# A change to a kernel

A Trainium2 kernel in raw Bass. Each change is traced through the code before it is run; then its result is given, and at the end why.

## The inputs

The reference program's inputs, by name, type and shape:

~~~text
x: float32 [8, 64, 256]
ctx_1024: float32 [8, 1601, 256]
L0_xattn_W_kv: float32 [256, 512]
L0_xattn_W_q: float32 [256, 256]
L0_xattn_W_proj: float32 [256, 256]
L0_xattn_b_proj: float32 [256]
L0_attn_Wq: float32 [256, 256]
L0_attn_bq: float32 [256]
L0_attn_Wk: float32 [256, 256]
L0_attn_bk: float32 [256]
L0_attn_Wv: float32 [256, 256]
L0_attn_bv: float32 [256]
L0_attn_Wo: float32 [256, 256]
L0_attn_bo: float32 [256]
L0_attn_layerscale: float32 [256]
L0_ffn_Wg: float32 [256, 1]
L0_ffn_Wq: float32 [256, 256]
L0_ffn_Wk: float32 [256, 256]
L0_ffn_Wv: float32 [256, 256]
L0_ffn_Wo: float32 [256, 256]
~~~

## The kernel

This version passes the check below. Parts that the changes do not touch are left out, as marked.

~~~python
import math
from contextlib import ExitStack
import concourse.bass as bass
from concourse import mybir
import numpy as np
LAG = 3
AHEAD = 4
K_AT = [0, 1, 2, 3]
AHEAD_AT = [23, 24, 25, 25]
A_AT = [5 + k // 2 for k in range(32)]
V_AT = [(3, 3), (4, 4), (5, 5), (5, 5), (6, 6)] + [(k, k + 1) for k in range(7, 23, 2)]
V_FIRST = 6
Q_AT, M_AT, T_AT = 2, 22, 24
CTX_AT = [6, 6, 12, 18]
LATE_FIRST = True
LO_AT = [0, 1, 3, 4, 5, 11, 17, 23, 24, 25]
def schedule(prepare=True, ahead=True):
    chunks = [(mh, c) for mh in range(2) for c in range(4)]
    steps, split = [], []
    def project(s):
        split.append(("D",) + s)
        return [s]
    def rests():
        out, split[:] = list(split), []
        return out
    for i in range(26):
        late = rests()
        units = [("A", u) for u, at in enumerate(A_AT) if at == i] if prepare else []
        steps += [("S", i)] + ([("R", i - 1)] if i > 0 else [])
        if prepare:
            steps += [("Q",)] if i == Q_AT else []
            steps += [("M",)] if i == M_AT else []
            for k, at in enumerate(K_AT):
                if at == i:
                    steps += project(("K",) + chunks[AHEAD + k] + (False,))
            if LATE_FIRST:
                steps += late
                late = []
            for kt, at in enumerate(V_AT):
                if i in at:
                    steps += [("W", kt)] if at[0] == i else []
                    if at[1] == i:
                        steps += late + project(("V", kt))
                        late = []
            steps += units[:len(units) // 2]
        steps += late
        for k, at in enumerate(AHEAD_AT):
            if ahead and at == i:
                steps += project(("K",) + chunks[k] + (True,))
        if i >= LAG:
            steps.append(("P", i - LAG))
        steps += units[len(units) // 2:]
        if prepare:
            steps += [("T",)] if i == T_AT else []
    steps.append(("R", 25))
    for i in range(26 - LAG, 26):
        steps += [("P", i)] + rests()
    steps.append(("E",))
    return steps
def preparation():
    chunks = [(mh, c) for mh in range(2) for c in range(4)]
    steps, late = [("G", 0), ("G", 1)], []
    for s in [("K",) + c + (False,) for c in chunks] + [("V", v) for v in range(V_FIRST)]:
        steps += ([("W", s[1])] if s[0] == "V" else []) + [s] + late
        late = [("D",) + s]
    steps += late + [("Q",)]
    more = [m for v in range(V_FIRST, 13) for m in (("W", v), ("V", v), ("D", "V", v))]
    more += [m for c in chunks[:AHEAD] for m in (("K",) + c + (True,), ("D", "K") + c + (True,))]
    for u in range(32):
        steps.append(("A", u))
        steps += more[len(more) * u // 32:len(more) * (u + 1) // 32]
    return steps + [("M",), ("T",)]
def perceiver_layer(nc, x, ctxT, w_kv, w_q, w_proj, vecs, w_attn, w_ffn, consts, ms_rows, out):
    f32, f16, bf16 = mybir.dt.float32, mybir.dt.float16, mybir.dt.bfloat16
    ALU, ACT, AX = mybir.AluOpType, mybir.ActivationFunctionType, mybir.AxisListType
    B, NQ, D = 8, 64, 256
    NK = ctxT.shape[3]
    H, DH = 16, 16
    HP = H // 2
    KT = -(-NK // 128)
    HALVES = 2 * KT
    EDGE = [0, 401, 801, 1201, 1601]
    UW = 401
    G_SP = 3
    UNITS = 4 * HP
    PJ_USES = 8 + KT
    NT = 4
    WS = 64.0
    MS = 4096.0
    EXP_SCALE = DH ** -0.5 / (WS * WS)
    EXP_SHIFT = 8.0
    DVE_LO = LO_AT
    POOL_LO = HALVES - len(DVE_LO)
    KD = 12
    EPS = 1e-5
    def knum(kt):
        return min(128, NK - 128 * kt)
    ctx = ExitStack()
    with ctx:
        def sb(name, shape, dt=f32):
            return ctx.enter_context(nc.sbuf_tensor(name, shape, dt))
        def sem(name):
            return ctx.enter_context(nc.semaphore(name))
        KsF = [sb(f"k_stack{i}", [128, HP * NK], f16) for i in range(2)]
        Ks = [k[:, :].rearrange("p (g k) -> p g k", g=HP) for k in KsF]
        ctx32 = [sb(f"ctx{i}", [128, 2, NK]) for i in range(2)]
        ctx_loF = [sb(f"ctx_lo{i}", [128, 2 * NK], f16) for i in range(2)]
        ctx_lo = [c[:, :].rearrange("p (c k) -> p c k", c=2) for c in ctx_loF]
        KhF, KlF = sb("k_hi", [128, 2 * NK], f16), sb("k_lo", [128, 2 * NK], f16)
        Kh, Kl = (k[:, :].rearrange("p (c k) -> p c k", c=2) for k in (KhF, KlF))
        VsF = [sb(f"v_stack{i}", [128, KT * HP * 65], f16) for i in range(2)]
        Vs = [v[:, :].rearrange("p (t g n) -> p t g n", t=KT, g=HP) for v in VsF]
        P32 = sb("probs", [128, 4, 512])
        Plo = sb("probs_lo", [128, 4, 512], f16)
        Qall = sb("q_stack_all", [128, HP, 2, B * NQ], f16)
        Qcur = [sb(f"q_stack{i}", [98, HP, 2, NQ], f16) for i in range(2)]
        attn_out = sb("attn_out", [128, B, 128])
        Wkv = sb("w_kv_hi", [128, 2, 2 * D], f16)
        Wkv_lo = sb("w_kv_lo", [128, 2, 2 * D], f16)
        CN = sb("consts_sb", [128, consts.shape[1]])
        ident = CN[:, 0:128]
        blk = CN[:, 128:256]
        id64 = CN[:, 256:320]
        low64 = CN[:, 320:384]
        hmask = CN[:, 384:392]
        hm2 = CN[:, 392:394]
        qmask = CN[:, 394:396]
        ident16 = sb("ident16", [128, 128], f16)
        x_sb = sb("x_rows", [128, NT, D])
        m2 = sb("unit_max", [128, HP, 4])
        mneg = sb("neg_max", [128, HP])
        mm = sb("neg_max_hilo", [128, HP, 2], f16)
        rsum = sb("rsum", [128, HP])
        vlo_part = sb("vlo_part", [128, HP, 32])
        osum = sb("osum", [128, HP, DH])
        stats = sb("stats", [128, 2 * NT, 6])
        mv = sb("mean_var", [128, 2 * NT, 2])
# ... lines 138 to 145 left out
        def words(buf, at, shape):
            if len(buf.shape) > 2:
                names = " ".join("abc"[:len(buf.shape) - 1])
                flat = buf[(slice(None),) * len(buf.shape)].rearrange(f"p {names} -> p ({names})")
            else:
                flat = buf[:, :]
            if buf.dtype != f32:
                flat = flat.bitcast(f32)
            v = flat[:, at:at + math.prod(shape)]
            if len(shape) == 2:
                return v.rearrange("p (a b) -> p a b", a=shape[0])
            if len(shape) == 3:
                return v.rearrange("p (a b c) -> p a b c", a=shape[0], b=shape[1])
            if len(shape) == 4:
                return v.rearrange("p (a b c d) -> p a b c d", a=shape[0], b=shape[1], c=shape[2])
            return v
        wkv32 = words(KsF[1], 0, [2, 2 * D])
        q_hi, q_lo = (KsF[1][:, at:at + 4 * B * NQ].rearrange("p (m h n) -> p m h n", m=2, h=2)
# ... lines 164 to 167 left out
        OT = words(KsF[0], 0, [2, B, NQ])
# ... lines 169 to 189 left out
        kblk = [words(KsF[1], 0, [8, NT * 128]), Qall[:, :, :, :].rearrange("p g h n -> p (g h n)").bitcast(f32)
                .rearrange("p (h n) -> p h n", h=8)]
        s3 = [words(VsF[0], 1024 * t, [H, NQ]) if t < 3 else words(VsF[1], 0, [H, NQ]) for t in range(NT)]
        pT = [words(VsF[1], 1024 + 1024 * t, [8, 128]) if t < 2 else words(P32, 1024 * (t - 2), [8, 128])
              for t in range(NT)]
        pT_lo = [Plo[:, 2 * t:2 * t + 2, :].rearrange("p a (g n) -> p (a g) n", g=4) if t < 2 else
                 KhF[:, 1024 * (t - 2):1024 * (t - 1)]
                 .rearrange("p (g n) -> p g n", g=8) for t in range(NT)]
        v3 = [(ctx_loF[0] if b < 6 else KlF)[:, 528 * (b % 6):528 * (b % 6) + 528]
              .rearrange("p (g n) -> p g n", g=8) for b in range(B)]
        max3x = [sb(f"max3_{t}", [128, H]) for t in range(NT)]
# ... lines 201 to 214 left out
        def reader(name):
            stem, _, rest = name.partition("_")
            n = [int(r) for r in rest.split("_")] if rest else []
            at = {"x1": lambda: (x1_ready, n[0] + 1), "xT1": lambda: (xT_dve, 1), "yT1": lambda: (xT_dve, 2),
                  "v": lambda: (v2_ready, n[0] + 1), "qT1": lambda: (qkT_dve, 1), "kT1": lambda: (qkT_dve, 2),
# ... lines 220 to 223 left out
            if stem in at:
                return at[stem]()
            if name == "k3_0":
                return kblk_act, 8
            if name == "k3_1":
                return kblk_dve, 8
            own = [u for u in uses if uses.index(u) % 8 == uses.index(name) % 8 and u in plain]
            return bank_free[uses.index(name) % 8], own.index(name) + 1
        plain = ["ot0", "ot1", "xT0", "yT0", "qT0", "kT0", "oT0", "q3_0", "q3_1", "zT0"] + [f"qk_{t}" for t in range(NT)]
        def done_by(stem, k):
            return reader(f"{stem}{k}")
        def use_bank(name):
            return ring[uses.index(name) % 8]
        bank = [ctx.enter_context(nc.psum_tensor(f"bank{i}", [128, 512], f32)) for i in range(2)]
        acc2 = ctx.enter_context(nc.psum_tensor("acc_banks", [128, 2, 512], f32))
        ab2 = ctx.enter_context(nc.psum_tensor("max_banks", [128, 2, 512], f32))
        pjb = [ctx.enter_context(nc.psum_tensor(f"pj{i}", [128, 512], f32)) for i in range(2)]
# ... lines 241 to 245 left out
        fills, xb_ready, q_sp, q_pool = sem("fills"), sem("xb_ready"), sem("q_rows_sp"), sem("q_rows_pool")
        ms_ready = sem("ms_rows_ready")
        ln_step, ln_rstd, xn_ready = sem("ln_step"), sem("ln_rstd"), sem("xn_ready")
        id16_ready, xnT_ps, xnT_ready = sem("id16_ready"), sem("xnT_ps"), sem("xnT_ready")
        q_ps, qh_ready, ql_ready = sem("q_ps"), sem("qh_ready"), sem("ql_ready")
        pj_ready, hi_done, pj_free = sem("pj_ready"), sem("hi_done"), sem("pj_free")
        a_ready, a_free = sem("a_ready"), sem("a_free")
        mm_step, mm_ready, mt_ready, m_rows = sem("mm_step"), sem("mm_ready"), sem("mt_ready"), sem("m_rows")
        qcur_ready, ks_ready = sem("qcur_ready"), [sem(f"ks_ready{i}") for i in range(2)]
        st_ready, exp_done, pv_done = sem("st_ready"), sem("exp_done"), sem("pv_done")
        lo_dve, lo_pool = sem("lo_dve"), sem("lo_pool")
        epi_step, vlo_copied, acc_free = sem("epi_step"), sem("vlo_copied"), sem("acc_free")
        attn_ready, tail_ps = sem("attn_ready"), sem("tail_ps")
        bank_free = [sem(f"bank_free{i}") for i in range(8)]
        ld_vec, ld_tw, x1_free = sem("ld_vec"), sem("ld_tail_weights"), sem("x1_free")
        ot_ready, x1_ready, x1b_ready = sem("ot_ready"), sem("x1_ready"), sem("x1b_ready")
        ve_ready, rstd_ready, xln_ready = sem("var_eps_ready"), sem("rstd_ready"), sem("xln_ready")
        xT_act, xT_dve, qkn_ready, v2_ready = sem("xT_act"), sem("xT_dve"), sem("qkn_ready"), sem("v2_ready")
        qkT_act, qkT_dve, sg_ready, aT_ready = sem("qkT_act"), sem("qkT_dve"), sem("sg_ready"), sem("aT_ready")
        aT_zero, oT_act, oT_dve, x2_ready = sem("aT_zero"), sem("oT_act"), sem("oT_dve"), sem("x2_ready")
        logit_ready, ge_ready, diag_ready = sem("logit_ready"), sem("ge_ready"), sem("diag_ready")
        q3_ready, kblk_act, kblk_dve = sem("q3_ready"), sem("kblk_act"), sem("kblk_dve")
        v3hi_ready, v3_ready, v3_ones = sem("v3hi_ready"), sem("v3_ready"), sem("v3_ones")
        s3_max, s3_sub, p3_ready = sem("s3_max"), sem("s3_sub"), sem("p3_ready")
        pT_ready, pTlo_ready, vlo3_ready, o3_ready = sem("pT_ready"), sem("pTlo_ready"), sem("vlo3_ready"), sem("o3_ready")
        zT_act, zT_dve, res_ready, stored = sem("zT_act"), sem("zT_dve"), sem("res_ready"), sem("stored")
        twice_ready = sem("twice_ready")
        dve_step, negm_ready = sem("dve_step"), sem("negm_ready")
        steady, first = schedule(), preparation()
        before_last, last_phase = schedule(ahead=False), schedule(prepare=False, ahead=False)
        def walk(engine, step):
            def run(steps, b, n, j):
                for s in steps:
                    ahead = s[-1] is True
                    step(s[:4] if s[0] == "D" else s[:3], b, n + 1 if ahead else n, j, j if ahead else 1 - j)
            run(first, -1, 0, 1)
            with engine.Fori(0, 3) as t:
                for j in range(2):
                    run(steady, 2 * t + j, 2 * t + j + 1, j)
            run(before_last, 6, 7, 0)
            run(last_phase, 7, None, 1)
        pj_order = [q[:3] for q in first if q[0] in ("K", "V") and q[-1] is not True]
        def pj_of(s, n, nb):
            idx = pj_order.index(s)
            return PJ_USES * n + idx, pjb[(PJ_USES * nb + idx) % 2]
        def probs_rest(eng, b, i, j, done):
            kn, g = knum(i // 2), (HALVES * j + i) % 4
            eng.wait_ge(exp_done, HALVES * b + i + 3)
            eng.tensor_tensor(out=Plo[0:kn, g, :], in0=P32[0:kn, g, :],
                              in1=P32[0:kn, g, :].bitcast(bf16)[:, 1::2], op=ALU.subtract).then_inc(done, 1)
        def query_rows(eng, g, done):
            eng.wait_ge(ql_ready, 2 * (g // 4) + 2)
            part = slice(32 * (g % 4), 32 * (g % 4) + 32)
            for row, src in ((0, q_hi), (32, q_hi), (64, q_lo)):
                eng.dma_start(Qall[row:row + 32, g, :, :], src[part, g // 4, :, :]).then_inc(done, 16)
        block = ctx.enter_context(nc.Block())
        @block.sync
        def _(sp):
            sp.dma_start(x_sb[:, :, :], x.rearrange("(t p) d -> p t d", p=128)).then_inc(ld_x, 16)
            sp.dma_start(CN[:, :], consts).then_inc(ld_const, 16)
            sp.dma_start(wkv32[:, :, :], w_kv.rearrange("(c p) n -> p c n", p=128)).then_inc(ld_wkv, 16)
            sp.dma_start(ctx32[0][:, :, :], ctxT[0].rearrange("c p k -> p c k")).then_inc(ctx_ld[0], 16)
            sp.dma_start(ctx32[1][:, :, :], ctxT[1].rearrange("c p k -> p c k")).then_inc(ctx_ld[1], 16)
            def key_operand(b, n, nb, mh):
                sp.wait_ge(pj_free, PJ_USES * n + pj_order.index(("K", mh, 3)) + 3)
                for g in range(4):
                    part = slice(32 * g, 32 * g + 32)
                    for row, src in ((0, Kh), (32, Kl), (64, Kh)):
                        sp.dma_start(Ks[nb][row:row + 32, 4 * mh + g, :],
                                     src[part, mh, :]).then_inc(ks_ready[mh], 16)
            def phase(b, n, nb, load):
                if load:
                    source = sp.snap(b + 2)
                    sp.wait_ge(pj_ready, PJ_USES * (b + 1))
                    sp.dma_start(ctx32[1 - nb][:, :, :],
                                 ctxT[bass.ds(source, 1)].rearrange("o c p k -> p (o c) k")).then_inc(ctx_ld[1 - nb], 16)
                for mh in range(2):
                    key_operand(b, n, nb, mh)
            sp.dma_start(KsF[0][96:98, :], ms_rows).then_inc(ms_ready, 16)
            for g in range(G_SP):
                query_rows(sp, g, q_sp)
            phase(-1, 0, 0, False)
            sp.wait_ge(q_sp, 48 * G_SP)
            sp.wait_ge(q_pool, 48 * (HP - G_SP))
            sp.dma_start(KsF[1][96:98, :], ms_rows).then_inc(ms_ready, 16)
            sp.dma_start(vec[:, :, :], vecs).then_inc(ld_vec, 16)
            sp.dma_start(w_projs[:, :, :], w_proj.rearrange("h p n -> p h n")).then_inc(ld_tw, 16)
            sp.dma_start(wa[:, :, :], w_attn.rearrange("(c p) n -> p c n", p=128)).then_inc(ld_tw, 16)
            sp.dma_start(wf[:, :, :], w_ffn.rearrange("(c p) n -> p c n", p=128)).then_inc(ld_tw, 16)
            with sp.Fori(0, 3) as t:
                for j in range(2):
                    phase(2 * t + j, 2 * t + j + 1, 1 - j, True)
            phase(6, 7, 1, False)
            out_rows = out.rearrange("(t p) d -> t p d", p=128)
            for t in range(NT):
                sp.wait_ge(res_ready, t + 1)
                sp.dma_start(out_rows[t], res[:, t, :]).then_inc(stored, 16)
            sp.wait_ge(stored, 16 * NT)
        @block.gpsimd
        def _(pool):
            for i in range(2):
                pool.memset(Vs[i][:, :, :, 32:33], WS).then_inc(fills, 1)
            pool.memset(epsc[:, :], EPS).then_inc(fills, 1)
            pool.memset(half[:, :], -0.5).then_inc(fills, 1)
            pool.wait_ge(fills, 4)
            pool.wait_ge(ln_step, 3)
            pool.tensor_tensor(out=rstd[:, 0:NT], in0=rstd[:, 0:NT], in1=half[:, 0:NT], op=ALU.pow).then_inc(ln_rstd, 1)
            pool.wait_ge(ctx_ld[0], 16)
            pool.tensor_tensor(out=ctx_lo[0][:, 1, :], in0=ctx32[0][:, 1, :],
                               in1=ctx32[0][:, 1, :].bitcast(bf16)[:, 1::2], op=ALU.subtract).then_inc(clo_ready, 2)
            for g in range(G_SP, HP):
                query_rows(pool, g, q_pool)
            pool.wait_ge(ctx_ld[1], 16)
            for c in range(2):
                pool.tensor_tensor(out=ctx_lo[1][:, c, :], in0=ctx32[1][:, c, :],
                                   in1=ctx32[1][:, c, :].bitcast(bf16)[:, 1::2], op=ALU.subtract).then_inc(clo_ready, 2)
            def phase(b, j, load):
                pieces = [(c, a) for c in range(2) for a in (0, 1)] if load else []
                for i in range(HALVES):
                    for _ in range(CTX_AT.count(i) if pieces else 0):
                        if len(pieces) == 4:
                            pool.wait_ge(ctx_ld[j], 8 * b + 32 if j == 0 else 8 * b + 24)
                        c, a = pieces.pop(0)
                        cols = slice(EDGE[2 * a], EDGE[2 * a + 2])
                        pool.tensor_tensor(out=ctx_lo[j][:, c, cols], in0=ctx32[j][:, c, cols],
                                           in1=ctx32[j][:, c, :].bitcast(bf16)[:, 2 * cols.start + 1:2 * cols.stop:2],
                                           op=ALU.subtract).then_inc(clo_ready, 1)
                    if i not in DVE_LO:
                        probs_rest(pool, b, i, j, lo_pool)
            with pool.Fori(0, 3) as t:
                for j in range(2):
                    phase(2 * t + j, j, True)
            phase(6, 0, False)
            phase(7, 1, False)
            pool.wait_ge(ld_vec, 16)
            pool.wait_ge(xn_ready, NT)
            for t in range(NT):
                pool.tensor_tensor(out=x_sb[:, t, :], in0=x_sb[:, t, :], in1=b_proj, op=ALU.add).then_inc(xb_ready, 1)
            pool.wait_ge(attn_ready, B)
            pool.memset(aT[:, :, :], 0.0).then_inc(aT_zero, 1)
            for b in range(B):
                pool.tensor_copy(v3[b][:, :, 32:34], hm2.unsqueeze(1).to_broadcast([128, 8, 2])).then_inc(v3_ones, 1)
            pool.tensor_tensor(out=vec[:, 4, :], in0=b_o, in1=lscale, op=ALU.mult).then_inc(x1_free, 1)
            for k, w in enumerate((NT, 2 * NT, NT)):
                pool.wait_ge(ve_ready, k + 1)
                pool.tensor_tensor(out=rstd[:, 0:w], in0=rstd[:, 0:w], in1=half[:, 0:w], op=ALU.pow)\
                    .then_inc(rstd_ready, 1)
                if k == 0:
                    pool.wait_ge(x1_free, 1)
                    pool.wait_ge(x1_ready, NT)
                    for t in range(NT):
                        pool.tensor_tensor(out=x1b[:, t, :], in0=x1[:, t, :], in1=vec[:, 4, :], op=ALU.add)\
                            .then_inc(x1b_ready, 1)
            pool.wait_ge(*reader("yT0"))
            pool.wait_ge(xT_dve, 2)
            for c in range(2):
                for twin in range(2):
                    pool.tensor_copy(xT2[:, c, :, twin, :], xT[:, c, :].rearrange("p (b n) -> p b n", b=B))\
                        .then_inc(twice_ready, 1)
            for t in range(NT):
                pool.wait_ge(s3_max, t + 1)
                pool.tensor_tensor(out=s3[t], in0=s3[t], in1=max3x[t][:, :].unsqueeze(2).to_broadcast([128, H, NQ]),
                                   op=ALU.subtract).then_inc(s3_sub, 1)
        @block.scalar
        def _(act):
            act.dma_start(wq32[:, :, :], w_q.rearrange("(c p) n -> p c n", p=128)).then_inc(ld_wq, 16)
            act.sem_inc(exp_done, 2)
            act.wait_ge(ld_const, 16)
            act.activation(ident16[:, :], ident, ACT.Copy).then_inc(id16_ready, 1)
            act.wait_ge(ld_wkv, 16)
            act.activation(Wkv[:, :, :], wkv32[:, :, :], ACT.Copy, scale=WS).then_inc(wh_ready, 1)
            for c in range(2):
                act.wait_ge(xnT_ps, c + 1)
                act.activation(xnT[:, c, :], ring[2 + c], ACT.Copy).then_inc(xnT_ready, 1)
            def step(s, b, n, j, nb):
                if s[0] == "S":
                    i = s[1]
                    kn, g = knum(i // 2), (HALVES * j + i) % 4
                    act.wait_ge(st_ready, HALVES * b + i + 1)
                    act.wait_ge(pv_done, HALVES * b + i + 1)
                    act.activation(P32[0:kn, g, :], bank[i % 2][0:kn, :], ACT.Exp, bias=EXP_SHIFT,
                                   scale=EXP_SCALE).then_inc(exp_done, 1)
                elif s[0] == "G":
                    mh = s[1]
                    act.wait_ge(q_ps, mh + 1)
                    for h2 in range(2):
                        act.activation(q_hi[:, mh, h2, :], ring[mh], ACT.Copy, scale=qmask[:, h2:h2 + 1])\
                            .then_inc(qh_ready, 1)
                elif s[0] == "K":
                    mh, c = s[1:]
                    p, pj = pj_of(s, n, nb)
                    if (mh, c) == (0, 0) and not (isinstance(n, int) and n == 0):
                        for half_of_heads in range(2):
                            act.wait_ge(ks_ready[half_of_heads], 16 * KD * n)
                    act.wait_ge(pj_ready, p + 1)
                    act.activation(Kh[:, mh, EDGE[c]:EDGE[c + 1]], pj[:, 0:EDGE[c + 1] - EDGE[c]], ACT.Copy)\
                        .then_inc(hi_done, 1)
                elif s[0] == "V":
                    kt = s[1]
                    p, pj = pj_of(s, n, nb)
                    kn = knum(kt)
                    if kt == 0 and not (isinstance(n, int) and n == 0):
                        act.wait_ge(pv_done, HALVES * b + 4)
                    act.wait_ge(pj_ready, p + 1)
                    act.activation(Vs[nb][0:kn, kt, :, 0:32],
                                   pj[0:kn, 0:D].rearrange("p (g n) -> p g n", g=HP), ACT.Copy)\
                        .then_inc(hi_done, 1)
                elif s[0] == "Q":
                    if not (isinstance(n, int) and n == 0):
                        act.wait_ge(st_ready, HALVES * b + 1)
                    else:
                        act.wait_ge(q_sp, 48 * G_SP)
                        act.wait_ge(q_pool, 48 * (HP - G_SP))
                    act.activation(Qcur[nb][0:96, :, :, :], Qall[0:96, :, :, bass.ds(n * NQ, NQ)], ACT.Copy)\
                        .then_inc(qcur_ready, 1)
                elif s[0] == "T":
                    act.wait_ge(mt_ready, n + 1)
                    act.activation(Qcur[nb][96:98, :, :, :].rearrange("p g h q -> p (g h q)"),
                                   ab2[96:98, :, :].rearrange("p a n -> p (a n)"), ACT.Copy)\
                        .then_inc(m_rows, 1)
                elif s[0] == "E":
                    act.wait_ge(pv_done, HALVES * (b + 1) + 4)
                    act.activation(vlo_part[:, :, :].rearrange("p (a g) n -> p a g n", a=2),
                                   acc2[:, :, 0:260].rearrange("p a (g n) -> p a g n", g=4)[:, :, :, 33:65],
                                   ACT.Copy).then_inc(vlo_copied, 1)
            walk(act, step)
            def taken(name):
                act.wait_ge(tail_ps, uses.index(name) + 1)
            def gone(ins, name):
                return ins.then_inc(bank_free[uses.index(name) % 8], 1)
            for k in range(2):
                taken(f"ot{k}")
# ... lines 478 to 510 left out
            for what, t in ffn_order:
# ... lines 512 to 514 left out
                elif what == "t":
                    for c in range(2):
                        taken(f"pT_{t}_{c}")
                        act.activation(pT[t][:, 4 * c:4 * c + 4, :],
                                       use_bank(f"pT_{t}_{c}").rearrange("p (g n) -> p g n", g=4), ACT.Copy)\
                            .then_inc(pT_ready, 1)
                else:
                    for c in range(2):
                        taken(f"pv_{t}_{c}")
                        if 2 * t + c:
                            act.wait_ge(o3_ready, 2 * t + c)
                        act.activation(vlo3[:, :, :], use_bank(f"pv_{t}_{c}")[:, 0:264]
                                       .rearrange("p (g n) -> p g n", g=4)[:, :, 34:66], ACT.Copy)\
                            .then_inc(vlo3_ready, 1)
            taken("zT0")
            gone(act.activation(o3T[:, 0, :], use_bank("zT0"), ACT.Copy), "zT0")
        @block.vector
        def _(dve):
            dve.sem_inc(pj_free, 2)
            dve.sem_inc(a_free, 2)
            dve.sem_inc(acc_free, 1)
            dve.wait_ge(ld_x, 16)
            for t in range(NT):
                last = dve.bn_stats(stats[:, t, :], x_sb[:, t, :])
            last.then_inc(ln_step, 1)
            dve.wait_ge(ln_step, 1)
            for t in range(NT):
                last = dve.bn_aggr(mv[:, t, :], stats[:, t, :])
            last.then_inc(ln_step, 1)
            dve.wait_ge(ln_step, 2)
            dve.wait_ge(fills, 4)
            dve.tensor_tensor(out=rstd[:, 0:NT], in0=mv[:, 0:NT, 1], in1=epsc[:, 0:NT], op=ALU.add)\
                .then_inc(ln_step, 1)
            dve.wait_ge(ln_rstd, 1)
            for t in range(NT):
                dve.tensor_scalar(xn[:, t, :], x_sb[:, t, :], mv[:, t, 0:1], rstd[:, t:t + 1],
                                  ALU.subtract, ALU.mult).then_inc(xn_ready, 1)
            dve.wait_ge(wh_ready, 1)
            dve.scalar_tensor_tensor(out=Wkv_lo[:, :, :], in0=wkv32[:, :, :], scalar=WS, in1=Wkv[:, :, :],
                                     op0=ALU.mult, op1=ALU.subtract).then_inc(wl_ready, 1)
            dve.wait_ge(ctx_ld[0], 16)
            dve.tensor_tensor(out=ctx_lo[0][:, 0, :], in0=ctx32[0][:, 0, :],
                              in1=ctx32[0][:, 0, :].bitcast(bf16)[:, 1::2], op=ALU.subtract).then_inc(clo_ready, 2)
            def step(s, b, n, j, nb):
                if s[0] == "R":
                    if s[1] in DVE_LO:
                        probs_rest(dve, b, s[1], j, lo_dve)
                elif s[0] == "G":
                    mh = s[1]
                    dve.wait_ge(qh_ready, 2 * mh + 2)
                    for h2 in range(2):
                        dve.scalar_tensor_tensor(out=q_lo[:, mh, h2, :], in0=ring[mh], scalar=qmask[:, h2:h2 + 1],
                                                 in1=q_hi[:, mh, h2, :], op0=ALU.mult, op1=ALU.subtract)\
                            .then_inc(ql_ready, 1)
                elif s[0] == "D":
                    s = s[1:]
                    p, pj = pj_of(s, n, nb)
                    dve.wait_ge(hi_done, p + 1)
                    if s[0] == "K":
                        mh, c = s[1:]
                        cols = slice(EDGE[c], EDGE[c + 1])
                        dve.tensor_tensor(out=Kl[:, mh, cols], in0=pj[:, 0:EDGE[c + 1] - EDGE[c]],
                                          in1=Kh[:, mh, cols], op=ALU.subtract).then_inc(pj_free, 1)
                    else:
                        kt, kn = s[1], knum(s[1])
                        V = Vs[nb]
                        dve.tensor_tensor(out=V[0:kn, kt, :, 33:65],
                                          in0=pj[0:kn, 0:D].rearrange("p (g n) -> p g n", g=HP),
                                          in1=V[0:kn, kt, :, 0:32], op=ALU.subtract).then_inc(pj_free, 1)
                elif s[0] == "A":
                    u = s[1]
                    dve.wait_ge(a_ready, UNITS * n + u + 1)
                    dve.tensor_reduce(m2[:, u // 4, u % 4:u % 4 + 1], ab2[:, u % 2, 0:UW], AX.X, ALU.max)\
                        .then_inc(a_free, 1)
                elif s[0] == "M":
                    dve.wait_ge(a_free, UNITS * (n + 1) + 2)
                    dve.tensor_reduce(mneg[:, :], m2[:, :, :], AX.X, ALU.max, negate=True).then_inc(mm_step, 1)
                    dve.wait_ge(mm_step, 2 * n + 1)
                    dve.tensor_scalar(mm[:, :, 0], mneg[:, :], 1.0 / MS, None, ALU.mult).then_inc(mm_step, 1)
                    dve.wait_ge(mm_step, 2 * n + 2)
                    dve.scalar_tensor_tensor(out=mm[:, :, 1], in0=mneg[:, :], scalar=1.0 / MS, in1=mm[:, :, 0],
                                             op0=ALU.mult, op1=ALU.subtract).then_inc(mm_ready, 1)
                elif s[0] == "E":
                    dve.wait_ge(vlo_copied, b + 1)
                    av = acc2[:, :, 0:260].rearrange("p a (g n) -> p a g n", g=4)
                    for h2 in range(2):
                        rows, cols = slice(64 * h2, 64 * h2 + 64), slice(16 * h2, 16 * h2 + 16)
                        dve.tensor_tensor(out=osum[rows, :, :].rearrange("p (a g) n -> p a g n", a=2),
                                          in0=av[rows, :, :, cols],
                                          in1=vlo_part[rows, :, cols].rearrange("p (a g) n -> p a g n", a=2),
                                          op=ALU.add).then_inc(epi_step, 1)
                    dve.reciprocal(rsum[:, :].rearrange("p (a g) -> p a g", a=2), av[:, :, :, 32])\
                        .then_inc(acc_free, 1)
                    dve.wait_ge(acc_free, b + 2)
                    dve.wait_ge(epi_step, 2 * b + 2)
                    dve.tensor_tensor(out=attn_out[:, bass.ds(b, 1), :].rearrange("p o (g n) -> p (o g) n", g=HP),
                                      in0=osum[:, :, :],
                                      in1=rsum[:, :].unsqueeze(2).to_broadcast([128, HP, DH]),
                                      op=ALU.mult).then_inc(attn_ready, 1)
            walk(dve, step)
            chain = [0]
            def link(ins):
                chain[0] += 1
                ins.then_inc(dve_step, 1)
                dve.wait_ge(dve_step, chain[0])
            def taken(name):
                dve.wait_ge(tail_ps, uses.index(name) + 1)
            def gone(ins, name):
                return ins.then_inc(bank_free[uses.index(name) % 8], 1)
            norms = [0]
            def norm(src, w, dst, done, order):
                for k in range(w):
                    ins = dve.bn_aggr(mv[:, k, :], stats[:, k, :])
                link(ins)
                dve.tensor_tensor(out=rstd[:, 0:w], in0=mv[:, 0:w, 1], in1=epsc[:, 0:w], op=ALU.add)\
                    .then_inc(ve_ready, 1)
                norms[0] += 1
                dve.wait_ge(rstd_ready, norms[0])
                for k in order:
                    dve.tensor_scalar(dst(k), src(k), mv[:, k, 0:1], rstd[:, k:k + 1], ALU.subtract, ALU.mult)\
                        .then_inc(done, 1)
# ... lines 636 to 648 left out
            def qk_block(k):
                return qk[:, k // 2, D * (k % 2):D * (k % 2) + D]
            def qk_stats(t):
                dve.wait_ge(*reader(f"qk_{t}"))
                for k in (2 * t, 2 * t + 1):
                    ins = dve.bn_stats(stats[:, k, :], qk_block(k))
                return ins
            for t in range(NT):
                taken(f"qk_{t}")
# ... lines 658 to 701 left out
            def rows_of(v):
                return v.unsqueeze(2).to_broadcast([128, NT, NQ])
            def cols_of(m):
                return m.unsqueeze(1).to_broadcast([128, NT, NQ])
            dve.tensor_tensor(out=diag, in0=cols_of(id64), in1=rows_of(gsm[:, 2, :]), op=ALU.mult)\
                .then_inc(diag_ready, 1)
            taken("gate")
            G = use_bank("gate")[:, 0:NT * NQ].rearrange("p (t n) -> p t n", t=NT)
# ... lines 710 to 736 left out
            for what, t in ffn_order:
# ... lines 738 to 744 left out
                elif what == "t":
                    for c in range(2):
                        dve.wait_ge(pT_ready, 2 * t + c + 1)
                        part = pT[t][:, 4 * c:4 * c + 4, :]
                        dve.tensor_tensor(out=pT_lo[t][:, 4 * c:4 * c + 4, :], in0=part,
                                          in1=part.bitcast(bf16)[:, :, 1::2], op=ALU.subtract).then_inc(pTlo_ready, 1)
                else:
                    for c in range(2):
                        dve.wait_ge(vlo3_ready, 2 * t + c + 1)
# ... lines 754 to 757 left out
                                          in0=o3s[:, :, :].rearrange("p g (h n) -> p (g h) n", h=2),
                                          in1=o3r[:, :, :].rearrange("p g h -> p (g h)").unsqueeze(2)
                                          .to_broadcast([128, 8, DH]),
                                          op=ALU.mult).then_inc(o3_ready, 1)
            taken("zT1")
            dve.tensor_copy(o3T[:, 1, :], use_bank("zT1")).then_inc(zT_dve, 1)
            for t in range(NT):
                taken(f"out_{t}")
                dve.scalar_tensor_tensor(out=res[:, t, :], in0=use_bank(f"out_{t}")[:, 0:D], scalar=gsm[:, 6, t:t + 1],
                                         in1=x2[:, t, :], op0=ALU.mult, op1=ALU.add).then_inc(res_ready, 1)
        @block.tensor
        def _(pe):
            pe.sem_inc(pv_done, 4)
            pe.wait_ge(ld_const, 16)
            for c in range(2):
                for t in range(NT):
                    pe.wait_ge(xn_ready, t + 1)
                    last = pe.transpose(ring[2 + c][:, 128 * t:128 * t + 128], xn[:, t, 128 * c:128 * c + 128],
                                        ident)
                last.then_inc(xnT_ps, 1)
            pe.wait_ge(xnT_ready, 2)
            pe.wait_ge(ld_wq, 16)
            def hi(nb, c, a, w):
                return ctx32[nb][:, c, :].bitcast(bf16)[:, 2 * a + 1:2 * (a + w):2]
            def step(s, b, n, j, nb):
                if s[0] == "S":
                    i = s[1]
                    kt, kn = i // 2, knum(i // 2)
                    if i == 0:
                        pe.wait_ge(m_rows, b + 1)
                        pe.wait_ge(ms_ready, 32)
                    pe.wait_ge(exp_done, HALVES * b + i + 1)
                    for q in range(4):
                        g = 4 * (i % 2) + q
                        last = pe.matmul(bank[i % 2][0:kn, 128 * q:128 * q + 128],
                                         Ks[j][0:98, g, 128 * kt:128 * kt + kn],
                                         Qcur[j][0:98, g, :, :].rearrange("p h q -> p (h q)"),
                                         start=True, stop=True)
                    last.then_inc(st_ready, 1)
                elif s[0] == "P":
                    i = s[1]
                    kt, kn, r = i // 2, knum(i // 2), (HALVES * j + i) % 4
                    if i == 0:
                        pe.wait_ge(pj_free, PJ_USES * (b + 1) + 2)
                        pe.wait_ge(acc_free, b + 1)
                    if i in DVE_LO:
                        pe.wait_ge(lo_dve, len(DVE_LO) * b + DVE_LO.index(i) + 1)
                    else:
                        pool_lo = [q for q in range(HALVES) if q not in DVE_LO]
                        pe.wait_ge(lo_pool, len(pool_lo) * b + pool_lo.index(i) + 1)
                    for q in range(4):
                        g = 4 * (i % 2) + q
                        o = acc2[:, i % 2, 65 * q:65 * q + 65]
                        pe.matmul(o, P32[0:kn, r, 128 * q:128 * q + 128].bitcast(bf16)[:, 1::2],
                                  Vs[j][0:kn, kt, g, :], start=(kt == 0 and q == 0), stop=False,
                                  skip_group_check=True)
                        last = pe.matmul(o[:, 0:33], Plo[0:kn, r, 128 * q:128 * q + 128],
                                         Vs[j][0:kn, kt, g, 0:33], start=False, stop=(kt == KT - 1),
                                         skip_group_check=True)
                    last.then_inc(pv_done, 1)
                elif s[0] == "G":
                    mh = s[1]
                    for c in range(2):
                        last = pe.matmul(ring[mh], wq32[:, c, 128 * mh:128 * mh + 128], xnT[:, c, :],
                                         start=(c == 0), stop=(c == 1))
                    last.then_inc(q_ps, 1)
                elif s[0] in "KVW":
                    p, pj = pj_of(("V", s[1]) if s[0] == "W" else s, n, nb)
                    if s == ("K", 0, 0):
                        pe.wait_ge(clo_ready, 4 * n + 4)
                        if isinstance(n, int) and n == 0:
                            pe.wait_ge(wl_ready, 1)
                    if s[0] != "V":
                        pe.wait_ge(pj_free, p + 1)
                    if s[0] == "K":
                        mh, c = s[1:]
                        a, w = EDGE[c], EDGE[c + 1] - EDGE[c]
                        mcol = slice(128 * mh, 128 * mh + 128)
                        todo = [(pj[:, 0:w], W[:, ch, mcol], m(nb, ch, a, w))
                                for ch in range(2)
                                for W, m in ((Wkv, hi), (Wkv_lo, hi),
                                             (Wkv, lambda nb, ch, a, w: ctx_lo[nb][:, ch, a:a + w]))]
                    else:
                        kt, kn = s[1], knum(s[1])
                        a = 128 * kt
                        todo = [(pj[0:kn, 0:D], m, W[:, ch, D:2 * D])
                                for ch in (range(1) if s[0] == "W" else range(1, 2))
                                for m, W in ((hi(nb, ch, a, kn), Wkv), (hi(nb, ch, a, kn), Wkv_lo),
                                             (ctx_lo[nb][:, ch, a:a + kn], Wkv))]
                    for k, (o, l, r) in enumerate(todo):
                        last = pe.matmul(o, l, r, start=(k == 0 and s[0] != "V"),
                                         stop=(k == len(todo) - 1 and s[0] != "W"))
                    if s[0] != "W":
                        last.then_inc(pj_ready, 1)
                elif s[0] == "A":
# ... lines 853 to 861 left out
                elif s[0] == "T":
                    pe.wait_ge(mm_ready, n + 1)
                    if isinstance(n, int) and n == 0:
                        pe.wait_ge(id16_ready, 1)
                    for g in range(HP):
# ... lines 867 to 871 left out
            def begin(name):
                k = uses.index(name)
                if k >= 8:
                    wait_for, count = reader(uses[k - 8])
                    pe.wait_ge(wait_for, count)
                return use_bank(name)
            def finish(ins):
                ins.then_inc(tail_ps, 1)
            def transposed(name, src, w=NT, written=None, count=0):
                o = begin(name)
                for t in range(w):
                    if written:
                        pe.wait_ge(written, count + t + 1)
                    last = pe.transpose(o[:, 128 * t:128 * t + 128], src(t), ident)
                finish(last)
            def product(o, pairs):
                for k, (l, r) in enumerate(pairs):
                    last = pe.matmul(o, l, r, start=(k == 0), stop=(k == len(pairs) - 1))
                return last
            tile = [slice(128 * t, 128 * t + 128) for t in range(NT)]
            pe.wait_ge(attn_ready, B)
# ... lines 893 to 950 left out
            for what, t in ffn_order:
# ... lines 952 to 959 left out
                elif what == "t":
                    pe.wait_ge(p3_ready, t + 1)
                    for c in range(2):
                        transposed(f"pT_{t}_{c}", lambda g: s3[t][:, 8 * c + 2 * g:8 * c + 2 * g + 2, :]
                                   .rearrange("p h n -> p (h n)"), 4)
                else:
                    if t == 0:
                        pe.wait_ge(v3_ones, B)
# ... lines 968 to 988 left out
def host_constants():
    import numpy as np
    p = np.arange(128)[:, None]
    c = np.arange(128)[None, :]
    parts = [p == c, p // 64 == c // 64, p % 64 == c[:, :64], c[:, :64] < p % 64, p // 16 == c[:, :8],
             64.0 * (p // 64 == c[:, :2]), 64.0 * ((p % 32) // 16 == c[:, :2])]
    return np.concatenate([np.asarray(m, np.float32) for m in parts], axis=1)
def kernel(**inputs):
    import numpy as np
# ... lines 998 to 1000 left out
    B, NQ, D = a["x"].shape
    NK = a["ctx_1024"].shape[1]
# ... lines 1003 to 1019 left out
    args = [nc.dram_tensor(k, v.shape, mybir.dt.from_np(v.dtype), kind="ExternalInput").ap() for k, v in arrays.items()]
    out = nc.dram_tensor("out", (B * NQ, D), mybir.dt.float32, kind="ExternalOutput").ap()
    perceiver_layer(nc, *args, out)
    r = run_bass_kernel_spmd(nc, [arrays], core_ids=[0])
    return r.results[0]["out"].reshape(B, NQ, D)
~~~

## The check

Each version is built for the chip and then run in the instruction-level simulator with its race detector on. The run must end, and the outputs must be finite and agree with the reference within bounds. A version can fail by a data race, a semaphore race, a deadlock, NaN or inf, wrong values, a read of memory that it has not written, or a refusal by the build. The simulator fills memory that was never written with NaN and refuses most reads of bytes that still belong to an earlier tile.

## Change 1, to the kernel above

~~~diff
--- before.py
+++ after.py
@@ -7,7 +7,7 @@
 AHEAD = 4
 K_AT = [0, 1, 2, 3]
 AHEAD_AT = [23, 24, 25, 25]
-A_AT = [5 + k // 2 for k in range(32)]
+A_AT = [6 + 17 * k // 32 for k in range(32)]
 V_AT = [(3, 3), (4, 4), (5, 5), (5, 5), (6, 6)] + [(k, k + 1) for k in range(7, 23, 2)]
 V_FIRST = 6
 Q_AT, M_AT, T_AT = 2, 22, 24
~~~

### Trace

1. The diff has one hunk. `A_AT` changes from `5 + k // 2` to `6 + 17 * k // 32` for k in 0..31. It is read only in `schedule()`, in `units = [("A", u) for u, at in enumerate(A_AT) if at == i]`. It moves the A steps, which touch `ab2` (max banks), `m2`, `a_ready` and `a_free`. No shape, buffer or semaphore count is altered. `preparation()` emits its own `("A", u)` for u in 0..31 and does not use `A_AT`.

2. The new positions by hand: k=0 and k=1 give 6 (17//32 = 0); k=2 and 3 give 7. In the middle, k=14 and 15 give 13 (238//32 = 255//32 = 7), k=16 gives 14 (272//32 = 8), and k=17 gives 15 (289//32 = 9). At the end, k=30 gives 21 (510//32 = 15) and k=31 gives 22 (527//32 = 16). So 17 half-steps are used; 14 and 22 hold one unit each, the other fifteen hold two, and the sum is 32. Every unit lands in 0..25, so none is dropped, and the order by u still ascends.

3. Does the later start break anything at i=6? Each unit now sits at or after its former place: unit 0 goes from 5 to 6, and unit 31 from 20 to 22. The K steps stay at 0..3 and `("Q",)` at 2, both before 6. The PE side of A is left out (lines 853 to 861), so its own waits are unseen. The order of A after K and Q in every engine's list is kept, so the start raises no objection in the printed lines.

4. Where does unit 31 stand relative to M? `Q_AT, M_AT, T_AT = 2, 22, 24`, so both fall in the trip i=22. The order in that trip is `("S", 22)`, `("R", 21)`, then `steps += [("M",)] if i == M_AT else []`, then V work, then `units[:len(units) // 2]`. With one unit, 1 // 2 = 0, so that slice is empty. Unit 31 comes from `steps += units[len(units) // 2:]`, after `steps.append(("P", i - LAG))`. The list therefore has M before `("A", 31)`. In the old version unit 31 was at 20, two trips before M.

5. Does M need unit 31? On the vector queue M begins with `dve.wait_ge(a_free, UNITS * (n + 1) + 2)`, with UNITS = 4 * 8 = 32. The printed increments of `a_free` are `dve.sem_inc(a_free, 2)` and one per A step, on `dve.tensor_reduce(m2[...]...).then_inc(a_free, 1)`. All are on the vector engine itself. In the first phase, n=0, `preparation()` places all 32 A steps before M: 2 + 32 = 34 equals the wait of 34, which passes and agrees with the constant.

6. The first trip of the loop follows: `run(steady, 2 * t + j, 2 * t + j + 1, j)` at t=0, j=0 gives b=0, n=1. M waits for 32 * 2 + 2 = 66. Before it the vector queue has issued units 0..30 of this phase, so `a_free` can reach 34 + 31 = 65. The 66th increment comes from `("A", 31)`, later in the same instruction stream. The wait cannot be passed, and the instruction that would satisfy it is never reached.

7. Could another engine supply the missing count? The printed scalar, gpsimd and sync code contains no increment of `a_free`. The part of the PE's A step that is left out cannot be inspected, but step 5 shows 34 at n=0 being made up exactly by the printed increments; an additional one per unit would let the wait pass before the reductions were done. Bass inserts no waits or reordering of its own here, and the vector queue is strict FIFO as the Trainium skill's page on TensorE states, so A 31 cannot overtake M.

8. What happens to the others? PE step T waits on `mm_ready` at n + 1, which only M's last instruction raises. The vector engine's later R and D steps also stop, so `lo_dve` and `pj_free` stall, and PE and the scalar engine halt behind them.

9. Could something fail sooner? Until i=22 of phase 0 the moved units only run later, each still guarded by `a_ready` and `a_free`. M's read of `m2` before unit 31 is never performed, since the wait blocks it, so stale maxima do not arise. The stall at M, certain on every schedule, is the first fault: the forecast is a deadlock in the first steady phase.

Verdict before the run: it deadlocks (chance of passing: 2 in 100).

### Result

The version deadlocked.

~~~text
DeadlockException: Deadlock detected!
simulate(): machine quiescent with 21 timeline(s) still parked — deadlock:
  core 0 I-165: parked on SemWait { wait: SyncWait { sync_type: semaphore, id: 125, ant_name: Some("pj_free"), wait_mode: sem_ge_reg, wait_value: None, wait_reg: Some("SP_tmp_162") }, receive_overhead_ns: 0 }
  core 0 I-1792: parked on SemWait { wait: SyncWait { sync_type: semaphore, id: 127, ant_name: Some("a_free"), wait_mode: sem_ge_reg, wait_value: None, wait_reg: Some("DVE_tmp_1789") }, receive_overhead_ns: 7 }
  core 0 I-352: parked on SemWait { wait: SyncWait { sync_type: semaphore, id: 136, ant_name: Some("exp_done"), wait_mode: sem_ge_reg, wait_value: None, wait_reg: Some("Pool_tmp_349") }, receive_overhead_ns: 35 }
  core 0 I-3626: parked on SemWait { wait: SyncWait { sync_type: semaphore, id: 125, ant_name: Some("pj_free"), wait_mode: sem_ge_reg, wait_value: None, wait_reg: Some("PE_tmp_3623") }, receive_overhead_ns: 29 }
[cut]
~~~

## Trying a fix

Step 6 found it: I-1792 is the vector queue's `a_free` wait, M's 66 with only 65 reachable because `("A", 31)` follows M in trip 22. A repair must put M after unit 31; moving M to trip 23 keeps the new `A_AT` whole.

~~~diff
--- before.py
+++ after.py
@@ -11,5 +11,5 @@
 V_AT = [(3, 3), (4, 4), (5, 5), (5, 5), (6, 6)] + [(k, k + 1) for k in range(7, 23, 2)]
 V_FIRST = 6
-Q_AT, M_AT, T_AT = 2, 22, 24
+Q_AT, M_AT, T_AT = 2, 23, 24
 CTX_AT = [6, 6, 12, 18]
 LATE_FIRST = True
~~~

Unit 31 now ends trip 22 and M opens trip 23, so `a_free` reaches 34 + 32 = 66 before the wait. T still follows at the end of trip 24, behind `mm_ready`, and no count changes. M's remaining waits rest on the vector engine's own increments, so no cycle appears. The remaining risk is an order assumed in the left-out lines of A or T, which is small because A and T keep their order. Chance of passing: 93 in 100.

The patched version passed the check.

The run confirms that with M in trip 23 all phases finish and the outputs agree; it was not run on a chip. The patch cures the order and keeps the whole new `A_AT`. It gives up one trip of distance between M and T, which stays at 24. Another place to mend is `A_AT` itself, with its last unit at 21 or earlier. The assumption about the left-out lines of A and T raised no fault in the run.

## Why change 1 failed

An engine cannot pass a wait that needs an increment which comes later in its own stream. Before the change, unit 31 in trip 20 kept every unit ahead of M in trip 22, although `schedule()` appends M before the units of its own trip. The Trainium skill's page on TensorE makes VectorE strict FIFO, so a chip would hang as well (not run).

The trace in hindsight. The trace reached the real cause. Step 4 decided it by the append order within the trip, and step 6 gave the counts; both hold. Steps 3 and 7 touch the left-out PE part of A; the parked `a_free` wait settles the doubt in step 7, since no other engine supplied the missing count. Step 8 foresaw the stall on `pj_free`, which the message shows for PE and SP. Step 9's forecast of no earlier fault also fits, and the patched version, which moves only M, showed no second fault behind it.

To carry over. When work units are respread over a fixed step list, compute the last unit's trip and compare it with the step that waits for all units. A unit in a later trip comes too late; if they share a trip, read the append order. A wait never ends if it needs an increment that follows it on the same engine and nothing else supplies the count.
